# A change to a kernel

A Trainium2 kernel in raw Bass. Each change is traced through the code before it is run; then its result is given, and at the end why.

## The inputs

From the reference program:

~~~python
kernel_name = 'mk_conv_preact_d2_conv_nchw32_r4_a6f6dc'
_drawn_inputs = setup_inputs
def setup_inputs(seed: int=0):
    np.random.seed(seed)
    _w = jnp.asarray
    def _rec_inputs():
        import jax
        import jax.numpy as jnp
        _gk = jax.random.key(seed)
        x = -0.0003482 + 1 * jax.random.normal(jax.random.fold_in(_gk, 1), (16, 32, 48, 48), jnp.float32)
        return x
    x = _rec_inputs()
    def _L0_conv_setup():
        import jax, jax.numpy as jnp
        import numpy as np
        K = 9
        PAD = 4
        N_OUT, C_IN = (32, 32)
        def _gaussian_kernels(weight, k):
            sx, sy = (weight[..., 0], weight[..., 1])
            rad = weight[..., 2] / 180.0 * jnp.pi
            c, s = (jnp.cos(rad), jnp.sin(rad))
            sx2, sy2 = (sx * sx, sy * sy)
            a = c * c * sx2 + s * s * sy2
            b = c * s * (sx2 - sy2)
            d = s * s * sx2 + c * c * sy2
            det = a * d - b * b
            ia, ib, id_ = (d / det, -b / det, a / det)
            ax = jnp.arange(k, dtype=jnp.float32) - k // 2
            xx = ax[None, :]
            yy = ax[:, None]
            q = ia[..., None, None] * (xx * xx) + 2.0 * ib[..., None, None] * (xx * yy) + id_[..., None, None] * (yy * yy)
            ker = jnp.exp(-0.5 * q)
            return ker / jnp.sum(ker, axis=(-2, -1), keepdims=True)
        key = jax.random.key(seed)
        k1, k2, k3, k4, k5 = jax.random.split(key, 5)
        x = jax.random.normal(k1, (16, C_IN, 48, 48), jnp.float32)
        sx = jax.random.uniform(k2, (N_OUT, C_IN), jnp.float32, 0.2, 4.0)
        sy = jax.random.uniform(k3, (N_OUT, C_IN), jnp.float32, 0.2, 4.0)
        th = jax.random.uniform(k4, (N_OUT, C_IN), jnp.float32, 0.0, 2.0 * np.pi)
        weight = jnp.stack([sx, sy, th], axis=-1)
        bias = jax.random.normal(k5, (N_OUT,), jnp.float32) * 0.01
        return {'x': x, 'weight': weight, 'bias': bias}
    _L0_conv_all = _L0_conv_setup()
    _L0_conv_in = {k: v for k, v in _L0_conv_all.items() if k in ('weight', 'bias')}
    del _L0_conv_all
    def _L1_conv_setup():
        import jax, jax.numpy as jnp
        import numpy as np
        key = jax.random.key(seed)
        k1, k2 = jax.random.split(key)
        x = jax.random.normal(k1, (8, 32, 63, 63), dtype=jnp.float32)
        weight = jax.random.normal(k2, (32, 32, 5, 5), dtype=jnp.float32)
        return {'x': x, 'weight': weight}
    _L1_conv_all = _L1_conv_setup()
    _L1_conv_in = {k: v for k, v in _L1_conv_all.items() if k in ('weight',)}
    del _L1_conv_all
    return {'x': x, 'L0_conv_weight': _L0_conv_in['weight'], 'L0_conv_bias': _L0_conv_in['bias'], 'L1_conv_weight': _L1_conv_in['weight']}
def setup_inputs(seed=0):
    import zlib
    import numpy as np
    out = dict(_drawn_inputs(seed))
    spreads = {}
    factors = {'L0_conv_bias': 8.0}
    for name, (base, spread) in spreads.items():
        noise = np.random.default_rng([zlib.crc32(name.encode()), seed]).standard_normal(out[name].shape)
        drawn = base * np.exp(spread * noise) if base else spread * noise
        out[name] = jnp.asarray(drawn.astype(out[name].dtype))
    for name, factor in factors.items():
        out[name] = (out[name] * factor).astype(out[name].dtype)
    return out
~~~

## The kernel

This version passes the check below. Parts that the changes do not touch are left out, as marked.

~~~python
from contextlib import ExitStack
import numpy as np
import concourse.bass as bass
from concourse import mybir
ALU = mybir.AluOpType
ACT = mybir.ActivationFunctionType
AX_X = mybir.AxisListType.X
F32 = mybir.dt.float32
F16 = mybir.dt.float16
BF16 = mybir.dt.bfloat16
I32 = mybir.dt.int32
P = 128
B, C, H, W = 16, 32, 48, 48
RB = P // C
T = H // RB
IMG = 2
NP = B // IMG
NQ = NP // 2
QI = 2 * IMG
ROW = IMG * W
PAIR = T * ROW
GROUPS = 16
N_GROUP = (C // GROUPS) * H * W
K1, K2 = 9, 5
PAD1 = 4
G1 = 3
KB1, KB2 = 3, 2
NE = KB1 * RB
NW2 = KB2 * RB
OUTN = 384
# ... lines 31 to 39 left out
X_SCALE = 64.0
W_SCALE = 4096.0
W2_SCALE = W_SCALE / P
UNIT = 1.0 / (X_SCALE * W_SCALE)
FIRST1 = (-2.0 / 9.0 * UNIT, UNIT / 180.0, UNIT / 180.0)
EVEN_ROWS = ((1.0, 1.0, 1.0), (1.0, 4.0, 16.0), (32.0, 8.0, 2.0))
ODD_ROWS = ((1.0, 1.0, 1.0), (2.0, 8.0, 32.0), (16.0, 4.0, 1.0))
OUT_FACTORS = (1 / 2, -1 / 2, 1.0, -1.0)
NF = len(OUT_FACTORS)
EPS = 1e-5
ROUND = 12582912.0
ROOT_BITS = float(0x5F3759DF + 6 * 2**23)
TWO_PI = 6.2831850
SMALL = 10
WARMING = 13
ZDMA = 6
BANKS1 = (0, 1, 2, 3, 4, 0, 1, 5)
BANKS2 = ((6, 2, 3, 0), (1, 4, 5, 6))
def table_constants():
# ... lines 59 to 64 left out
    fac = np.tile(np.array(OUT_FACTORS) / (X_SCALE * W_SCALE), (P, 1))
    return np.concatenate([yy, yy * yy, mask, gm, fac], axis=1).astype(np.float32)
def build(nc, x, w0, bias, w1, tables, out):
    with ExitStack() as ctx:
        def sb(name, shape, dt=F32):
            return ctx.enter_context(nc.sbuf_tensor(name, shape, dt))
        def sem(name):
            return ctx.enter_context(nc.semaphore(name))
        X = sb("X", [P, NP * PAIR])
        P1 = sb("P1", [P, NT1, ROWS1 * ROW])
        NZ, NPAD = (T + 1) * ROW, (T + 1) * ROW2
        work = sb("work", [P, 6 * K1 * P])
        Z = [work[:, b * NZ:(b + 1) * NZ] for b in range(2)]
# ... lines 78 to 80 left out
        SLOT = {1: 0, 2: 1, 3: 2, 4: 3, 5: 4, 6: 5}
# ... lines 82 to 93 left out
        sums = {c: sb(f"sums{c}", [P, 2 * QI]) for c in (1, 2)}
# ... lines 95 to 112 left out
        ca = s32_1[:, 0:4, :]
        def ca_rows(k):
            return ca[:, k - 1, :].rearrange("p (e o) -> p e o", o=C)
        ak = sb("ak", [P, 4, C])
        arg = sb("arg", [P, K1, NE * C])
# ... lines 118 to 130 left out
        banks = ctx.enter_context(nc.psum_tensor("banks", [P, 8, 512], F32))
        STAT = {1: banks[:, 7, 0:2 * QI], 2: banks[:, 7, 2 * QI:4 * QI]}
        WMEAN = banks[:, 7, 4 * QI:4 * QI + 1]
        READS = ((1, 0), (1, 1), "mean", (1, 2), (2, 0), (1, 3), (2, 1), (2, 2), (2, 3))
        x_loaded = [sem(f"x_loaded{i}") for i in range(B)]
        tab_loaded = sem("tab_loaded")
        prm_loaded = sem("prm_loaded")
# ... lines 138 to 142 left out
        stage_zero = sem("stage_zero")
        consts_set = sem("consts_set")
        ones_set = sem("ones_set")
        sums_done = {c: sem(f"sums{c}_done") for c in (1, 2)}
        stat_mm = sem("stat_mm")
        stat_read = sem("stat_read")
        small = {c: sem(f"small{c}") for c in (1, 2)}
# ... lines 150 to 159 left out
        out_done = {c: sem(f"out{c}_done") for c in (1, 2)}
        dve_w = sem("dve_w")
        exponents_pool = sem("exponents_pool")
# ... lines 163 to 172 left out
        def image(n, i):
            return pair(n).rearrange("p (t m x) -> p t m x", t=T, m=IMG)[:, :, i, :]
# ... lines 175 to 196 left out
        def out2(n, k):
            return pair(n).rearrange("p (t y) -> p t y", y=ROW)[:, k:k + 3 * M2 + 1:M2, :]
        def tiled2(v):
            return v.rearrange("p (t y) -> p t y", t=TILES2)
# ... lines 201 to 210 left out
        def per_chan(v):
            return v.unsqueeze(1).to_broadcast([P, NE, C])
        centre = arg[:, PAD1, :].rearrange("p (e o) -> p e o", o=C)
# ... lines 214 to 218 left out
        def flat2(v):
            return v.rearrange("p j e -> p (j e)")
        PADDED2 = ((1, 1 + W, 1, 0, W, 1), (0, W2, W2 - 1, 1, 3, 1), (W + 1, W + 3, 1, W - 2, W - 4, -1))
        block = ctx.enter_context(nc.Block())
        def wait(eng, s, v):
            if v <= 0:
                return
            eng.wait_ge(s, v)
        MARK = {}
# ... lines 228 to 272 left out
        def _(dve):
            count = [0]
            def done(ins):
                count[0] += 1
                ins.then_inc(dve_w, 1)
            def stage_end():
                dve.wait_ge(dve_w, count[0])
# ... lines 280 to 321 left out
            def exponents():
# ... lines 323 to 329 left out
                stage_end()
                MARK["centre"] = count[0]
                btf = bt[:, :, :].rearrange("p e o -> p (e o)")
                taps = iter(range(1 - PAD1, K1))
                def next_exponent():
                    t = next(taps, None)
                    if t is None:
                        return
                    if t < 0:
                        done(tt(ca_rows(-t), centre, per_chan(ak[:, -t - 1, :]), ALU.add))
                        MARK["offset", -t] = count[0]
                        return
                    if t == PAD1:
                        t = next(taps)
                    k = t - PAD1
                    if abs(k) == PAD1:
                        dve.wait_ge(exponents_pool, 2)
                    else:
                        dve.wait_ge(dve_w, MARK["offset", abs(k)])
                    done(stt(arg[:, t, :], btf, float(k), ca[:, abs(k) - 1, :], mul, ALU.add))
                    if t % 3 == 2:
                        MARK["exponents", t // 3] = count[0]
                first_stats(next_exponent)
                for _ in range(K1):
                    next_exponent()
            def kernel_group(g):
                dve.wait_ge(exp_done, g + 1)
                at = slice(3 * g, 3 * g + 3)
                done(tt(slot(2)[:, at, :], block1(0)[:, at, :], block1(2)[:, at, :], ALU.add))
                stage_end()
                done(tt(slot(1)[:, at, :], slot(2)[:, at, :], block1(1)[:, at, :], ALU.add))
                stage_end()
                done(nc.vector.tensor_reduce(ksg[:, g, :], slot(1)[:, at, :].rearrange("p k (r o) -> p o (k r)", o=C), AX_X, ALU.add))
                stage_end()
                if g > 0:
                    done(tt(ksum[:, :], ksg[:, 0, :] if g == 1 else ksum[:, :], ksg[:, g, :], ALU.add))
# ... lines 366 to 389 left out
            def layer2_largest():
                dve.wait_ge(stage_loaded, 16 * RB)
                done(nc.vector.tensor_reduce(wmax[:, :], stage[:, :, :].rearrange("p o e -> p (o e)"), AX_X, ALU.max,
                                             apply_absolute_value=True))
                MARK["largest2"] = count[0]
            def layer2_sums():
                dve.wait_ge(stage_loaded, 16 * RB)
                for i, op in ((1, ALU.add), (2, ALU.subtract)):
                    tt(w2_at(i), block2(0), block2(1), op).then_inc(sums2_ready, 1)
# ... lines 399 to 410 left out
            def low_layer2():
                dve.wait_ge(sums2_ready, 2)
                dve.wait_ge(ends2_ready, 2)
                for k, i in enumerate(S2):
                    dve.wait_ge(wh2_done, k + 1)
                    stt(wl[2][:, i, :], flat2(g2t[:, i, :, :]), wsc[:, 0:1], wh[2][:, i, :], ALU.mult,
                        ALU.subtract).then_inc(wl2_done, 1)
            def first_stats(fill):
                mean, ex2 = mom[1][:, 0, :], mom[1][:, 1, :]
                steps = [0]
                def landed(ins):
                    steps[0] += 1
                    ins.then_inc(first_step_done, 1)
                    fill()
                    dve.wait_ge(first_step_done, steps[0])
                dve.wait_ge(stat_mm, 1)
                landed(nc.vector.tensor_copy(mom[1][:, :, :].rearrange("p a b -> p (a b)"), STAT[1]))
                landed(stt(msq[1][:, :], mean, -1.0, mean, ALU.mult, ALU.mult))
                landed(tt(var[1][:, :], ex2, msq[1][:, :], ALU.add))
                landed(ts(vare[1][:, :], var[1][:, :], 0.0, EPS, ALU.max, ALU.add))
                landed(ts(rcp[1][:, :].bitcast(I32), vare[1][:, :].bitcast(I32), -0.5, ROOT_BITS, ALU.mult, ALU.add))
                for _ in range(3):
                    landed(stt(msq[1][:, :], vare[1][:, :], -0.5 / (X_SCALE * X_SCALE), rcp[1][:, :], ALU.mult, ALU.mult))
                    landed(tt(var[1][:, :], msq[1][:, :], rcp[1][:, :], ALU.mult))
                    landed(stt(rcp[1][:, :], var[1][:, :], 1.5, rcp[1][:, :], ALU.add, ALU.mult))
                nc.vector.tensor_copy(gsc[1][:, :], rcp[1][:, :]).then_inc(small[1], SMALL - 1)
                stt(gof[1][:, :], mean, -1.0, rcp[1][:, :], ALU.mult, ALU.mult).then_inc(small[1], 1)
            def small_stats(c, n):
                at = READS.index((c, n)) + 1
                dve.wait_ge(stat_mm, at)
                wait(dve, norm_done[c], QI * n)
                nc.vector.tensor_copy(mom[c][:, :, :].rearrange("p a b -> p (a b)"), STAT[c]).then_inc(stat_read, 1)
                mean, ex2 = mom[c][:, 0, :], mom[c][:, 1, :]
                dve.wait_ge(stat_read, at - 1)
                at = SMALL * n
                stt(msq[c][:, :], mean, -1.0, mean, ALU.mult, ALU.mult).then_inc(small[c], 2)
                dve.wait_ge(small[c], at + 2)
                tt(var[c][:, :], ex2, msq[c][:, :], ALU.add).then_inc(small[c], 1)
                dve.wait_ge(small[c], at + 3)
                ts(vare[c][:, :], var[c][:, :], 0.0, EPS, ALU.max, ALU.add).then_inc(small[c], 1)
                dve.wait_ge(std_done[c], n + 1 if c == 2 else n)
                nc.vector.reciprocal(rcp[c][:, :], std[c][:, :]).then_inc(small[c], 1)
                dve.wait_ge(small[c], at + 5)
                stt(msq[c][:, :], vare[c][:, :], 1.0 / (X_SCALE * X_SCALE), rcp[c][:, :], ALU.mult, ALU.mult).then_inc(small[c], 1)
                dve.wait_ge(small[c], at + 6)
                tt(var[c][:, :], msq[c][:, :], rcp[c][:, :], ALU.mult).then_inc(small[c], 1)
                dve.wait_ge(small[c], at + 7)
                ts(msq[c][:, :], var[c][:, :], -0.5, 1.5, ALU.mult, ALU.add).then_inc(small[c], 1)
                dve.wait_ge(small[c], at + 8)
                tt(gsc[c][:, :], msq[c][:, :], rcp[c][:, :], ALU.mult).then_inc(small[c], 1)
                dve.wait_ge(small[c], at + 9)
                stt(gof[c][:, :], mean, -1.0, gsc[c][:, :], ALU.mult, ALU.mult).then_inc(small[c], 1)
# ... lines 463 to 466 left out
            def outer_sum1(qd):
                dve.wait_ge(norm_done[1], QI * (qd + 1))
                wait(dve, s_done[1], 8 * qd)
                part(tt(part_two("U"), d1_two(1), d1_two(5), ALU.add))
            def near1(qd):
                part(tt(part_two("A"), d1_two(1), d1_two(3), ALU.subtract))
# ... lines 473 to 477 left out
            def stream1(qd, i):
                wait(dve, hi_done[1], 8 * qd)
                wait(dve, lo_done[1], 8 * qd)
                if i in (1, 2):
                    parts_at(qd, 3)
                    ins = tt(s1_at(i), even("U"), odd("U"), ALU.add if i == 1 else ALU.subtract)
                elif i == 0:
                    parts_at(qd, 5)
                    ins = stt(s1_at(0), even("A"), -5.25, s1_at(0), ALU.mult, ALU.add)
                elif i == 7:
                    parts_at(qd, 6)
                    ins = stt(s1_at(7), odd("B"), -5.25, s1_at(7), ALU.mult, ALU.add)
                elif i in (3, 4):
                    parts_at(qd, 7)
                    ins = stt(s1_at(i), even("U"), 0.5, odd("U"), ALU.mult, ALU.add if i == 3 else ALU.subtract)
                else:
                    parts_at(qd, 8)
                    ins = stt(s1_at(i), odd("A"), 0.5 if i == 5 else -0.5, even("A"), ALU.mult, ALU.add)
                ins.then_inc(s_done[1], 1)
            def ends1(qd):
                wait(dve, hi_done[1], 8 * qd)
                wait(dve, lo_done[1], 8 * qd)
                part(tt(s1_at(0), d1(0), d1(6), ALU.subtract))
                part(tt(s1_at(7), d1(7), d1(1), ALU.subtract))
            def wide1(qd):
                parts_at(qd, 4)
                dve.wait_ge(s_done[1], 8 * qd + 2)
                part(stt(part_two("U"), part_two("B"), 4.0, part_two("A"), ALU.mult, ALU.add))
                dve.wait_ge(s_done[1], 8 * qd + 3)
                parts_at(qd, 7)
                part(stt(part_two("A"), part_two("A"), 4.0, part_two("B"), ALU.mult, ALU.add))
# ... lines 509 to 514 left out
            def streams2(n):
                dve.wait_ge(norm_done[2], IMG * (n + 1))
                wait(dve, hi_done[2], 4 * n)
                wait(dve, lo_done[2], 4 * n)
                tt(tiled2(s32_2[:, 1, :]), d2(n, 1), d2(n, 2), ALU.add).then_inc(s_done[2], 1)
                tt(tiled2(s32_2[:, 2, :]), d2(n, 2), d2(n, 1), ALU.subtract).then_inc(s_done[2], 1)
                tt(tiled2(s32_2[:, 0, :]), d2(n, 0), d2(n, 2), ALU.subtract).then_inc(s_done[2], 1)
                tt(tiled2(s32_2[:, 3, :]), d2(n, 1), d2(n, 3), ALU.subtract).then_inc(s_done[2], 1)
            def product1(k):
                return banks[:, BANKS1[k], 0:OUTN]
            def product2(n, k):
                return banks[:, BANKS2[n % 2][k], 0:OUTN]
            def middle1(qd, g):
                k, f = (1, 5, 7)[g], FIRST1[g]
                dve.wait_ge(conv_mm[1], 8 * qd + k + 1)
                dve.wait_ge(m_read[1], 3 * qd + g + 1)
                wait(dve, out_done[1], 20 * qd + (0, 8, 14)[g])
                stt(ps[1][:, :], product1(k), f, mb[1][:, :], ALU.mult, ALU.add).then_inc(mid_done[1], 1)
                stt(pd[1][:, :], product1(k), -f, mb[1][:, :], ALU.mult, ALU.add).then_inc(mid_done[1], 1)
            def rows1(qd, g):
                for which, src, factors in ((0, ps, EVEN_ROWS), (1, pd, ODD_ROWS)):
                    dve.wait_ge(mid_done[1], 6 * qd + 2 * g + which + 1)
                    for i in range(3):
                        k = 2 * i + which
                        if g > 0:
                            dve.wait_ge(out_done[1], 20 * qd + 8 if g == 1 else 20 * qd + 8 + 3 * which + i + 1)
                        stt(out1(qd, k), tiled1(src[1][:, :]), factors[g][i], out1(qd, k), ALU.mult, ALU.add).then_inc(out_done[1], 1)
            def end1(qd, k):
                row = 0 if k == 2 else M1 - 1
                dve.wait_ge(conv_mm[1], 8 * qd + k + 1)
                dve.wait_ge(out_done[1], 20 * qd + 6)
                stt(out1(qd, row), tiled1(product1(k)), UNIT, out1(qd, row), ALU.mult, ALU.add).then_inc(out_done[1], 1)
            def middle2(n):
                dve.wait_ge(conv_mm[2], 4 * n + 2)
                dve.wait_ge(m_read[2], n + 1)
                wait(dve, out_done[2], 5 * n)
                stt(ps[2][:, :], product2(n, 1), osc2[:, 0:1], mb[2][:, :], ALU.mult, ALU.add).then_inc(mid_done[2], 1)
                stt(pd[2][:, :], product2(n, 1), osc2[:, 1:2], mb[2][:, :], ALU.mult, ALU.add).then_inc(mid_done[2], 1)
            def rows2(n):
                for k, (src, m) in enumerate(((ps, 1), (pd, 2), (ps, 1))):
                    dve.wait_ge(mid_done[2], 2 * n + m)
                    tt(out2(n, k), out2(n, k), tiled2(src[2][:, :]), ALU.add).then_inc(out_done[2], 1)
            def end2(n, k):
                row = 0 if k == 2 else M2 - 1
                dve.wait_ge(conv_mm[2], 4 * n + k + 1)
                dve.wait_ge(out_done[2], 5 * n + (1 if k == 2 else 3))
                stt(out2(n, row), tiled2(product2(n, k)), osc2[:, k:k + 1], out2(n, row), ALU.mult, ALU.add).then_inc(out_done[2], 1)
            def streams1_near(qd):
                outer_sum1(qd)
                near1(qd)
                inner1(qd)
                far1(qd)
                stream1(qd, 1)
                stream1(qd, 2)
            def streams1_far(qd):
                ends1(qd)
                stream1(qd, 0)
                stream1(qd, 7)
                wide1(qd)
                for i in (3, 4, 5, 6):
                    stream1(qd, i)
            def low_halves(c, n, ks):
                for k in ks:
                    low_half(c, n, k)
            def first_quad():
                angles()
                covariance()
                exponents()
                for g in range(G1):
                    kernel_group(g)
                outer_sum1(0)
                near1(0)
# ... lines 587 to 595 left out
                low_kernel(0)
                dve.wait_ge(dve_w, MARK["block1"])
                made(2, block1(1), -2.0, slot(1), ALU.mult, ALU.add)
                low_half(1, 0, 1)
# ... lines 600 to 635 left out
                rows1(0, 0)
                end1(0, 2)
                end1(0, 3)
                streams1_near(1)
                low_halves(1, 1, range(2))
                middle1(0, 1)
                rows1(0, 1)
                layer2_largest()
                streams1_far(1)
                low_halves(1, 1, range(2, 4))
                middle1(0, 2)
                rows1(0, 2)
                low_halves(1, 1, range(4, 8))
                layer2_sums()
            def second_quad():
                layer2_scale()
                middle1(1, 0)
                rows1(1, 0)
                small_stats(1, 2)
                end1(1, 2)
                end1(1, 3)
                small_stats(2, 0)
                low_layer2()
                streams1_near(2)
                low_halves(1, 2, range(2))
                streams2(0)
                low_halves(2, 0, range(4))
                middle1(1, 1)
                rows1(1, 1)
                streams2(1)
                streams1_far(2)
                low_halves(1, 2, range(2, 6))
                middle1(1, 2)
                rows1(1, 2)
                low_halves(1, 2, range(6, 8))
            def evict2(n):
                middle2(n)
                rows2(n)
                end2(n, 2)
                end2(n, 3)
            def layer2_pairs(qd):
                evict2(2 * qd)
                evict2(2 * qd + 1)
            def step(qd):
                middle2(2 * qd - 4)
                rows2(2 * qd - 4)
                low_halves(2, 2 * qd - 3, range(4))
                end2(2 * qd - 4, 2)
                end2(2 * qd - 4, 3)
                if qd + 1 < NQ:
                    small_stats(1, qd + 1)
                small_stats(2, qd - 1)
                evict2(2 * qd - 3)
                streams2(2 * qd - 2)
                low_halves(2, 2 * qd - 2, range(4))
                middle1(qd, 0)
                rows1(qd, 0)
                end1(qd, 2)
                end1(qd, 3)
                if qd + 1 < NQ:
                    streams1_near(qd + 1)
                    low_halves(1, qd + 1, range(2))
                middle1(qd, 1)
                rows1(qd, 1)
                streams2(2 * qd - 1)
                if qd + 1 < NQ:
                    streams1_far(qd + 1)
                    low_halves(1, qd + 1, range(2, 6))
                middle1(qd, 2)
                rows1(qd, 2)
                if qd + 1 < NQ:
                    low_halves(1, qd + 1, range(6, 8))
            def last_steps():
                n = 2 * NQ - 4
                middle2(n)
                rows2(n)
                low_halves(2, n + 1, range(4))
                end2(n, 2)
                end2(n, 3)
                small_stats(2, NQ - 1)
                middle2(n + 1)
                rows2(n + 1)
                streams2(n + 2)
                end2(n + 1, 2)
                low_halves(2, n + 2, range(4))
                end2(n + 1, 3)
                streams2(n + 3)
                middle2(n + 2)
                rows2(n + 2)
                low_halves(2, n + 3, range(4))
                end2(n + 2, 2)
                end2(n + 2, 3)
                evict2(n + 3)
            first_quad()
            second_quad()
# ... lines 731 to 734 left out
        def _(act):
            for k in range(2, RB):
                act.dma_start(prm[k * C:(k + 1) * C], w0.rearrange("o c j -> c o j")).then_inc(prm_loaded, 16)
            act.dma_start(tab[:, :], tables).then_inc(tab_loaded, 16)
            def channel_sums(c, qd, images=range(QI)):
                if c == 2:
                    act.wait_ge(out_done[1], 20 * (qd + 1))
                if qd > 0:
                    act.wait_ge(stat_mm, READS.index((c, qd - 1)) + 1)
                waste = junk[:, c - 1, :].rearrange("p (t x) -> p t x", t=T)
                count = 2 * images[0]
                for i in images:
                    n, m = 2 * qd + i // IMG, i % IMG
                    if c == 1:
                        act.wait_ge(x_loaded[n * IMG + m], 16 * RB)
                    for kind, function in ((0, ACT.Identity), (1, ACT.Square)):
                        wait(act, sums_done[c], 2 * QI * qd + count)
                        col = QI * kind + i
                        nc.scalar.activation(waste, image(n, m), function,
                                             accum_out=sums[c][:, col:col + 1]).then_inc(sums_done[c], 1)
                        count += 1
            def standard_deviation(c, qd):
                act.wait_ge(small[c], SMALL * qd + 4)
                nc.scalar.activation(std[c][:, :], vare[c][:, :], ACT.Sqrt,
                                     scale=1.0 / (X_SCALE * X_SCALE)).then_inc(std_done[c], 1)
            def normalise1(qd):
                act.wait_ge(small[1], SMALL * (qd + 1))
                wait(act, s_done[1], 8 * qd)
                act.wait_ge(pads_zero, 2)
                for i in range(QI):
                    h, m = i // IMG, i % IMG
                    for t in range(TILES1):
                        dst = P1[:, TILES1 * h + t, :].rearrange("p (r m x) -> p r m x", m=IMG, x=W)[:, 1 - t:ROWS1 - t, m, :]
                        src = image(2 * qd + h, m)[:, (M1 - 1) * t:(M1 - 1) * t + ROWS1 - 1, :]
                        ins = nc.scalar.activation(dst, src, ACT.Identity, bias=gof[1][:, i:i + 1], scale=gsc[1][:, i:i + 1])
                    ins.then_inc(norm_done[1], 1)
            def normalise2(n):
                qd = n // 2
                act.wait_ge(small[2], SMALL * (qd + 1))
                act.wait_ge(z_loaded[n % 2], ZDMA * 16 * (n // 2 + 1))
                wait(act, s_done[2], 4 * (n - 1))
                for m in range(IMG):
                    i = (n % 2) * IMG + m
                    src = Z[n % 2].rearrange("p (t m x) -> p t m x", m=IMG, x=W)[:, :, m, :]
                    dst = P2[n % 2].rearrange("p (t m x) -> p t m x", m=IMG, x=W2)[:, :, m, :]
                    for d0, d1_, ds_, s0, s1, ss in PADDED2:
                        ins = nc.scalar.activation(dst[:, :, d0:d1_:ds_], src[:, :, s0:s1:ss], ACT.Identity,
                                                   bias=gof[2][:, i:i + 1], scale=gsc[2][:, i:i + 1])
                    ins.then_inc(norm_done[2], 1)
            def high_half(c, n, k):
                i = (S1 if c == 1 else S2)[k]
                per = 8 if c == 1 else 4
                act.wait_ge(s_done[c], per * n + k + 1)
                wait(act, conv_mm[c], per * (n - 1) + k + 1)
                src = s32_1[:, i, :] if c == 1 else s32_2[:, i, :]
                nc.scalar.copy(hi[c][:, i, :], src).then_inc(hi_done[c], 1)
            def high_halves(c, n, ks):
                for k in ks:
                    high_half(c, n, k)
            def read_m1(qd, g):
                k = (0, 4, 6)[g]
                act.wait_ge(conv_mm[1], 8 * qd + k + 1)
                wait(act, mid_done[1], 6 * qd + 2 * g)
                src = banks[:, BANKS1[k], 0:OUTN]
                nc.scalar.activation(mb[1][:, :], src, ACT.Identity, bias=bias_c[1 if g == 0 else 2][:, 0:1],
                                     scale=FIRST1[g]).then_inc(m_read[1], 1)
            def read_m2(n):
                act.wait_ge(conv_mm[2], 4 * n + 1)
                wait(act, mid_done[2], 2 * n)
                nc.scalar.activation(mb[2][:, :], banks[:, BANKS2[n % 2][0], 0:OUTN], ACT.Identity,
                                     bias=bias_c[2][:, 0:1], scale=osc2[:, 0:1]).then_inc(m_read[2], 1)
            def high_kernel(k):
                i = S1[k]
                dst = wh[1][:, i, :].rearrange("p (k e) -> p k e", k=K1)
                if k == 0:
                    for g in range(G1):
                        act.wait_ge(dve_w, MARK["weights1", g])
                        at = slice(3 * g, 3 * g + 3)
                        nc.scalar.copy(dst[:, at, :], weight1(i)[:, at, :]).then_inc(wh1_done, 1)
                else:
                    act.wait_ge(dve_w, MARK["weights", i])
                    nc.scalar.copy(dst, weight1(i)).then_inc(wh1_done, 1)
            def high_layer2():
                act.wait_ge(stage_loaded, 16 * RB)
                for b in range(KB2):
                    nc.scalar.copy(w2_at(3 * b), block2(b)).then_inc(ends2_ready, 1)
                act.wait_ge(dve_w, MARK["scale2"])
                act.wait_ge(sums2_ready, 2)
                act.wait_ge(ends2_ready, 2)
                for i in S2:
                    nc.scalar.mul(wh[2][:, i, :], flat2(g2t[:, i, :, :]), wsc[:, 0:1]).then_inc(wh2_done, 1)
            act.wait_ge(dve_w, MARK["angle"])
            nc.scalar.activation(sc[:, :, :], frac[:, :, :], ACT.Sin, scale=TWO_PI).then_inc(sin_done, 1)
            channel_sums(1, 0)
            act.wait_ge(consts_set, 1)
            nc.scalar.activation(warm[:, :], bias_c[2][:, :], ACT.Exp)
            for g in range(G1):
                act.wait_ge(dve_w, MARK["exponents", g])
                nc.scalar.activation(ker[:, 3 * g:3 * g + 3, :], arg[:, 3 * g:3 * g + 3, :], ACT.Exp).then_inc(exp_done, 1)
            normalise1(0)
            high_half(1, 0, 0)
# ... lines 836 to 850 left out
            high_half(1, 0, 6)
            high_kernel(5)
            standard_deviation(1, 1)
            normalise1(1)
            high_half(1, 0, 7)
            high_kernel(6)
            high_kernel(7)
            high_halves(1, 1, range(2))
            read_m1(0, 1)
            channel_sums(1, 2)
            high_halves(1, 1, range(2, 4))
            read_m1(0, 2)
            high_halves(1, 1, range(4, 8))
            read_m1(1, 0)
            standard_deviation(1, 2)
            channel_sums(2, 0)
            high_layer2()
            standard_deviation(2, 0)
            normalise1(2)
            normalise2(0)
            high_halves(1, 2, range(2))
            high_halves(2, 0, range(4))
            read_m1(1, 1)
            normalise2(1)
            channel_sums(1, 3)
            read_m1(1, 2)
            high_halves(1, 2, range(2, 8))
            for qd in range(2, NQ):
                read_m2(2 * qd - 4)
                high_halves(2, 2 * qd - 3, range(4))
                channel_sums(2, qd - 1)
                if qd + 1 < NQ:
                    standard_deviation(1, qd + 1)
                standard_deviation(2, qd - 1)
                read_m2(2 * qd - 3)
                normalise2(2 * qd - 2)
                if qd + 1 < NQ:
                    normalise1(qd + 1)
                high_halves(2, 2 * qd - 2, range(4))
                read_m1(qd, 0)
                normalise2(2 * qd - 1)
                if qd + 1 < NQ:
                    high_halves(1, qd + 1, range(2))
                read_m1(qd, 1)
                if qd + 1 < NQ:
                    high_halves(1, qd + 1, range(2, 6))
                read_m1(qd, 2)
                if qd + 1 < NQ:
                    high_halves(1, qd + 1, range(6, 8))
            n = 2 * NQ - 4
            read_m2(n)
            high_halves(2, n + 1, range(4))
            channel_sums(2, NQ - 1)
            standard_deviation(2, NQ - 1)
            read_m2(n + 1)
            normalise2(n + 2)
# ... lines 907 to 910 left out
            read_m2(n + 3)
            act.wait_ge(out_done[2], 5 * NP)
            for i in range(IMG):
                for k in range(RB // 2, RB):
                    act.dma_start(dram_rows(out, NP - 1, i, k), rows(NP - 1, i, k)).then_inc(stored, 16)
        @block.gpsimd
        def _(pool):
# ... lines 918 to 924 left out
            pool.wait_ge(tab_loaded, 16)
            pool.wait_ge(dve_w, MARK["quadratic"])
            tt(bt[:, :, :], per_row(yy_t), per_chan(q[:, 14, :]), ALU.mult).then_inc(exponents_pool, 1)
            pool.wait_ge(dve_w, MARK["centre"])
            tt(ca_rows(4), centre, per_chan(ak[:, 3, :]), ALU.add).then_inc(exponents_pool, 1)
        @block.tensor
        def _(pe):
            def bank7(key):
                at = READS.index(key)
                if at > 0:
                    pe.wait_ge(first_step_done, 1)
                wait(pe, stat_read, at - 1)
            def stats(c, qd):
                pe.wait_ge(sums_done[c], 2 * QI * (qd + 1))
                bank7((c, qd))
                nc.tensor.matmul(STAT[c], group_t, sums[c][:, :], start=True, stop=True).then_inc(stat_mm, 1)
            def weight_mean():
                pe.wait_ge(ones_set, 1)
                pe.wait_ge(dve_w, MARK["largest2"])
                bank7("mean")
                nc.tensor.matmul(WMEAN, ones[:, :], wmax[:, :], start=True, stop=True).then_inc(stat_mm, 1)
            def conv1(qd, k):
                i = S1[k]
# ... lines 948 to 967 left out
            GROUP_NEED = (2, 2, 3)
# ... lines 969 to 989 left out
            def layer1(qd, k):
                bank = BANKS1[k]
                if bank in held:
                    pe.wait_ge(*held[bank])
                conv1(qd, k)
                held[bank] = READ1[k](qd)
            def layer2(n, k):
                bank = BANKS2[n % 2][k]
                if bank in held:
                    pe.wait_ge(*held[bank])
                if n == 0:
                    pe.wait_ge(wh2_done, k + 1)
                    pe.wait_ge(wl2_done, k + 1)
                conv2(n, k)
                held[bank] = READ2[k](n)
            pe.wait_ge(tab_loaded, 16)
            stats(1, 0)
            pe.wait_ge(exp_done, G1)
            for _ in range(WARMING):
                nc.tensor.matmul(banks[:, 6, 0:P], group_t, group_t, start=True, stop=True)
# ... lines 1010 to 1012 left out
                    stats(1, 1)
            for k in range(8):
                layer1(1, k)
                if k == 0:
                    weight_mean()
                if k == 1:
                    stats(1, 2)
                if k == 3:
                    stats(2, 0)
            for qd in range(2, NQ):
                for k in range(4):
                    layer2(2 * qd - 4, k)
                if qd + 1 < NQ:
                    stats(1, qd + 1)
                stats(2, qd - 1)
                for k in range(4):
                    layer2(2 * qd - 3, k)
                for k in range(8):
                    layer1(qd, k)
            n = 2 * NQ - 4
            for k in range(4):
                layer2(n, k)
            stats(2, NQ - 1)
            for m in range(n + 1, NP):
                for k in range(4):
                    layer2(m, k)
def kernel(x, L0_conv_weight, L0_conv_bias, L1_conv_weight):
    import concourse.bacc as bacc
    from concourse.bass_utils import run_bass_kernel_spmd
    nc = bacc.Bacc("TRN2", target_bir_lowering=False, num_devices=1)
    arrays = {
        "x": np.ascontiguousarray(x),
        "w0": np.ascontiguousarray(L0_conv_weight),
        "bias": np.ascontiguousarray(L0_conv_bias),
        "w1": np.ascontiguousarray(L1_conv_weight),
        "tables": table_constants(),
    }
    args = [nc.dram_tensor(f"in_{k}", a.shape, mybir.dt.from_np(a.dtype), kind="ExternalInput").ap()
            for k, a in arrays.items()]
    out = nc.dram_tensor("out", (B, C, H, W), F32, kind="ExternalOutput").ap()
    build(nc, *args, out)
    r = run_bass_kernel_spmd(nc, [{f"in_{k}": a for k, a in arrays.items()}], core_ids=[0])
    return r.results[0]["out"]
~~~

## The check

Each version is built for the chip and then run in the instruction-level simulator with its race detector on. The run must end, and the outputs must be finite and agree with the reference within bounds. A version can fail by a data race, a semaphore race, a deadlock, NaN or inf, wrong values, a read of memory that it has not written, or a refusal by the build. The simulator fills memory that was never written with NaN and refuses most reads of bytes that still belong to an earlier tile.

## Change 1, to the kernel above

~~~diff
--- before.py
+++ after.py
@@ -4,7 +4,7 @@
 from concourse import mybir
 ALU = mybir.AluOpType
 ACT = mybir.ActivationFunctionType
-AX_X = mybir.AxisListType.X
+AX_X, AX_XY = mybir.AxisListType.X, mybir.AxisListType.XY
 F32 = mybir.dt.float32
 F16 = mybir.dt.float16
 BF16 = mybir.dt.bfloat16
@@ -131,7 +131,7 @@
         banks = ctx.enter_context(nc.psum_tensor("banks", [P, 8, 512], F32))
         STAT = {1: banks[:, 7, 0:2 * QI], 2: banks[:, 7, 2 * QI:4 * QI]}
         WMEAN = banks[:, 7, 4 * QI:4 * QI + 1]
-        READS = ((1, 0), (1, 1), "mean", (1, 2), (2, 0), (1, 3), (2, 1), (2, 2), (2, 3))
+        READS = ((1, 0), (1, 1), "mean", (2, 0), (1, 2), (1, 3), (2, 1), (2, 2), (2, 3))
         x_loaded = [sem(f"x_loaded{i}") for i in range(B)]
         tab_loaded = sem("tab_loaded")
         prm_loaded = sem("prm_loaded")
@@ -143,6 +143,7 @@
         stage_zero = sem("stage_zero")
         consts_set = sem("consts_set")
         ones_set = sem("ones_set")
+        plain_sums = sem("plain_sums")
         sums_done = {c: sem(f"sums{c}_done") for c in (1, 2)}
         stat_mm = sem("stat_mm")
         stat_read = sem("stat_read")
@@ -330,28 +331,19 @@
                 stage_end()
                 MARK["centre"] = count[0]
                 btf = bt[:, :, :].rearrange("p e o -> p (e o)")
-                taps = iter(range(1 - PAD1, K1))
-                def next_exponent():
-                    t = next(taps, None)
-                    if t is None:
-                        return
-                    if t < 0:
-                        done(tt(ca_rows(-t), centre, per_chan(ak[:, -t - 1, :]), ALU.add))
-                        MARK["offset", -t] = count[0]
-                        return
-                    if t == PAD1:
-                        t = next(taps)
+                for k in (3, 2, 1):
+                    done(tt(ca_rows(k), centre, per_chan(ak[:, k - 1, :]), ALU.add))
+                    MARK["offset", k] = count[0]
+                for t in range(K1):
                     k = t - PAD1
-                    if abs(k) == PAD1:
-                        dve.wait_ge(exponents_pool, 2)
-                    else:
-                        dve.wait_ge(dve_w, MARK["offset", abs(k)])
-                    done(stt(arg[:, t, :], btf, float(k), ca[:, abs(k) - 1, :], mul, ALU.add))
+                    if k != 0:
+                        if abs(k) == PAD1:
+                            dve.wait_ge(exponents_pool, 2)
+                        else:
+                            dve.wait_ge(dve_w, MARK["offset", abs(k)])
+                        done(stt(arg[:, t, :], btf, float(k), ca[:, abs(k) - 1, :], mul, ALU.add))
                     if t % 3 == 2:
                         MARK["exponents", t // 3] = count[0]
-                first_stats(next_exponent)
-                for _ in range(K1):
-                    next_exponent()
             def kernel_group(g):
                 dve.wait_ge(exp_done, g + 1)
                 at = slice(3 * g, 3 * g + 3)
@@ -415,13 +407,12 @@
                     dve.wait_ge(wh2_done, k + 1)
                     stt(wl[2][:, i, :], flat2(g2t[:, i, :, :]), wsc[:, 0:1], wh[2][:, i, :], ALU.mult,
                         ALU.subtract).then_inc(wl2_done, 1)
-            def first_stats(fill):
+            def first_stats():
                 mean, ex2 = mom[1][:, 0, :], mom[1][:, 1, :]
                 steps = [0]
                 def landed(ins):
                     steps[0] += 1
                     ins.then_inc(first_step_done, 1)
-                    fill()
                     dve.wait_ge(first_step_done, steps[0])
                 dve.wait_ge(stat_mm, 1)
                 landed(nc.vector.tensor_copy(mom[1][:, :, :].rearrange("p a b -> p (a b)"), STAT[1]))
@@ -559,6 +550,10 @@
                 dve.wait_ge(conv_mm[2], 4 * n + k + 1)
                 dve.wait_ge(out_done[2], 5 * n + (1 if k == 2 else 3))
                 stt(out2(n, row), tiled2(product2(n, k)), osc2[:, k:k + 1], out2(n, row), ALU.mult, ALU.add).then_inc(out_done[2], 1)
+            def last_plain_sum(i):
+                dve.wait_ge(out_done[1], 20 * NQ)
+                dve.wait_ge(stat_mm, READS.index((2, NQ - 2)) + 1)
+                nc.vector.tensor_reduce(sums[2][:, i:i + 1], image(2 * NQ - 2 + i // IMG, i % IMG), AX_XY, ALU.add).then_inc(plain_sums, 1)
             def streams1_near(qd):
                 outer_sum1(qd)
                 near1(qd)
@@ -580,6 +575,7 @@
                 angles()
                 covariance()
                 exponents()
+                first_stats()
                 for g in range(G1):
                     kernel_group(g)
                 outer_sum1(0)
@@ -636,94 +632,108 @@
                 rows1(0, 0)
                 end1(0, 2)
                 end1(0, 3)
+                middle1(0, 1)
                 streams1_near(1)
                 low_halves(1, 1, range(2))
-                middle1(0, 1)
                 rows1(0, 1)
-                layer2_largest()
-                streams1_far(1)
+                ends1(1)
+                stream1(1, 0)
+                stream1(1, 7)
                 low_halves(1, 1, range(2, 4))
                 middle1(0, 2)
                 rows1(0, 2)
+                layer2_largest()
+                wide1(1)
+                for i in (3, 4, 5, 6):
+                    stream1(1, i)
                 low_halves(1, 1, range(4, 8))
+            def second_quad():
                 layer2_sums()
-            def second_quad():
+                middle1(1, 0)
                 layer2_scale()
-                middle1(1, 0)
                 rows1(1, 0)
-                small_stats(1, 2)
                 end1(1, 2)
                 end1(1, 3)
                 small_stats(2, 0)
                 low_layer2()
-                streams1_near(2)
-                low_halves(1, 2, range(2))
                 streams2(0)
                 low_halves(2, 0, range(4))
                 middle1(1, 1)
                 rows1(1, 1)
+                small_stats(1, 2)
                 streams2(1)
-                streams1_far(2)
-                low_halves(1, 2, range(2, 6))
+                streams1_near(2)
+                low_halves(1, 2, range(2))
                 middle1(1, 2)
                 rows1(1, 2)
-                low_halves(1, 2, range(6, 8))
+                streams1_far(2)
+                low_halves(1, 2, range(2, 8))
             def evict2(n):
                 middle2(n)
                 rows2(n)
                 end2(n, 2)
                 end2(n, 3)
-            def layer2_pairs(qd):
-                evict2(2 * qd)
-                evict2(2 * qd + 1)
             def step(qd):
-                middle2(2 * qd - 4)
-                rows2(2 * qd - 4)
-                low_halves(2, 2 * qd - 3, range(4))
-                end2(2 * qd - 4, 2)
-                end2(2 * qd - 4, 3)
+                a, b = 2 * qd - 4, 2 * qd - 3
+                middle2(a)
+                rows2(a)
+                low_halves(2, b, range(2))
+                end2(a, 2)
+                low_halves(2, b, range(2, 4))
+                end2(a, 3)
+                middle2(b)
                 if qd + 1 < NQ:
                     small_stats(1, qd + 1)
+                rows2(b)
+                end2(b, 2)
+                end2(b, 3)
                 small_stats(2, qd - 1)
-                evict2(2 * qd - 3)
-                streams2(2 * qd - 2)
-                low_halves(2, 2 * qd - 2, range(4))
+                if qd + 1 < NQ:
+                    streams1_near(qd + 1)
                 middle1(qd, 0)
                 rows1(qd, 0)
+                streams2(a + 2)
+                low_halves(2, a + 2, range(4))
+                if qd + 1 < NQ:
+                    low_halves(1, qd + 1, range(2))
                 end1(qd, 2)
                 end1(qd, 3)
                 if qd + 1 < NQ:
-                    streams1_near(qd + 1)
-                    low_halves(1, qd + 1, range(2))
+                    streams1_far(qd + 1)
+                    low_halves(1, qd + 1, range(2, 4))
                 middle1(qd, 1)
                 rows1(qd, 1)
-                streams2(2 * qd - 1)
-                if qd + 1 < NQ:
-                    streams1_far(qd + 1)
-                    low_halves(1, qd + 1, range(2, 6))
+                streams2(b + 2)
+                if qd + 1 < NQ:
+                    low_halves(1, qd + 1, range(4, 6))
                 middle1(qd, 2)
                 rows1(qd, 2)
                 if qd + 1 < NQ:
                     low_halves(1, qd + 1, range(6, 8))
             def last_steps():
                 n = 2 * NQ - 4
+                for i in range(QI):
+                    last_plain_sum(i)
                 middle2(n)
                 rows2(n)
-                low_halves(2, n + 1, range(4))
+                low_halves(2, n + 1, range(2))
                 end2(n, 2)
+                low_halves(2, n + 1, range(2, 4))
                 end2(n, 3)
+                middle2(n + 1)
                 small_stats(2, NQ - 1)
-                middle2(n + 1)
                 rows2(n + 1)
                 streams2(n + 2)
+                low_halves(2, n + 2, range(2))
                 end2(n + 1, 2)
-                low_halves(2, n + 2, range(4))
+                low_halves(2, n + 2, range(2, 4))
                 end2(n + 1, 3)
                 streams2(n + 3)
                 middle2(n + 2)
                 rows2(n + 2)
-                low_halves(2, n + 3, range(4))
+                low_halves(2, n + 3, range(2))
                 end2(n + 2, 2)
+                low_halves(2, n + 3, range(2, 4))
                 end2(n + 2, 3)
                 evict2(n + 3)
             first_quad()
@@ -736,18 +746,19 @@
             for k in range(2, RB):
                 act.dma_start(prm[k * C:(k + 1) * C], w0.rearrange("o c j -> c o j")).then_inc(prm_loaded, 16)
             act.dma_start(tab[:, :], tables).then_inc(tab_loaded, 16)
-            def channel_sums(c, qd, images=range(QI)):
+            def channel_sums(c, qd, images=range(QI), shared=False):
                 if c == 2:
                     act.wait_ge(out_done[1], 20 * (qd + 1))
                 if qd > 0:
                     act.wait_ge(stat_mm, READS.index((c, qd - 1)) + 1)
                 waste = junk[:, c - 1, :].rearrange("p (t x) -> p t x", t=T)
-                count = 2 * images[0]
+                kinds = ((1, ACT.Square),) if shared else ((0, ACT.Identity), (1, ACT.Square))
+                count = len(kinds) * images[0]
                 for i in images:
                     n, m = 2 * qd + i // IMG, i % IMG
                     if c == 1:
                         act.wait_ge(x_loaded[n * IMG + m], 16 * RB)
-                    for kind, function in ((0, ACT.Identity), (1, ACT.Square)):
+                    for kind, function in kinds:
                         wait(act, sums_done[c], 2 * QI * qd + count)
                         col = QI * kind + i
                         nc.scalar.activation(waste, image(n, m), function,
@@ -825,9 +836,10 @@
                     nc.scalar.mul(wh[2][:, i, :], flat2(g2t[:, i, :, :]), wsc[:, 0:1]).then_inc(wh2_done, 1)
             act.wait_ge(dve_w, MARK["angle"])
             nc.scalar.activation(sc[:, :, :], frac[:, :, :], ACT.Sin, scale=TWO_PI).then_inc(sin_done, 1)
-            channel_sums(1, 0)
+            channel_sums(1, 0, range(3))
             act.wait_ge(consts_set, 1)
             nc.scalar.activation(warm[:, :], bias_c[2][:, :], ACT.Exp)
+            channel_sums(1, 0, range(3, 4))
             for g in range(G1):
                 act.wait_ge(dve_w, MARK["exponents", g])
                 nc.scalar.activation(ker[:, 3 * g:3 * g + 3, :], arg[:, 3 * g:3 * g + 3, :], ACT.Exp).then_inc(exp_done, 1)
@@ -851,56 +863,59 @@
             high_half(1, 0, 6)
             high_kernel(5)
             standard_deviation(1, 1)
-            normalise1(1)
             high_half(1, 0, 7)
             high_kernel(6)
             high_kernel(7)
+            normalise1(1)
+            read_m1(0, 1)
             high_halves(1, 1, range(2))
-            read_m1(0, 1)
-            channel_sums(1, 2)
+            read_m1(0, 2)
             high_halves(1, 1, range(2, 4))
-            read_m1(0, 2)
             high_halves(1, 1, range(4, 8))
             read_m1(1, 0)
-            standard_deviation(1, 2)
             channel_sums(2, 0)
             high_layer2()
             standard_deviation(2, 0)
-            normalise1(2)
             normalise2(0)
-            high_halves(1, 2, range(2))
             high_halves(2, 0, range(4))
             read_m1(1, 1)
+            channel_sums(1, 2)
             normalise2(1)
-            channel_sums(1, 3)
+            standard_deviation(1, 2)
+            normalise1(2)
             read_m1(1, 2)
-            high_halves(1, 2, range(2, 8))
+            high_halves(1, 2, range(8))
             for qd in range(2, NQ):
-                read_m2(2 * qd - 4)
-                high_halves(2, 2 * qd - 3, range(4))
+                a, b = 2 * qd - 4, 2 * qd - 3
+                read_m2(a)
+                high_halves(2, b, range(4))
+                if qd + 1 < NQ:
+                    channel_sums(1, qd + 1)
+                read_m2(b)
+                if qd + 1 < NQ:
+                    standard_deviation(1, qd + 1)
                 channel_sums(2, qd - 1)
-                if qd + 1 < NQ:
-                    standard_deviation(1, qd + 1)
                 standard_deviation(2, qd - 1)
-                read_m2(2 * qd - 3)
-                normalise2(2 * qd - 2)
+                read_m1(qd, 0)
                 if qd + 1 < NQ:
                     normalise1(qd + 1)
-                high_halves(2, 2 * qd - 2, range(4))
-                read_m1(qd, 0)
-                normalise2(2 * qd - 1)
+                normalise2(a + 2)
+                high_halves(2, a + 2, range(4))
                 if qd + 1 < NQ:
                     high_halves(1, qd + 1, range(2))
+                normalise2(b + 2)
+                if qd + 1 < NQ:
+                    high_halves(1, qd + 1, range(2, 4))
                 read_m1(qd, 1)
                 if qd + 1 < NQ:
-                    high_halves(1, qd + 1, range(2, 6))
+                    high_halves(1, qd + 1, range(4, 6))
                 read_m1(qd, 2)
                 if qd + 1 < NQ:
                     high_halves(1, qd + 1, range(6, 8))
             n = 2 * NQ - 4
             read_m2(n)
             high_halves(2, n + 1, range(4))
-            channel_sums(2, NQ - 1)
+            channel_sums(2, NQ - 1, shared=True)
             standard_deviation(2, NQ - 1)
             read_m2(n + 1)
             normalise2(n + 2)
@@ -935,7 +950,10 @@
                     pe.wait_ge(first_step_done, 1)
                 wait(pe, stat_read, at - 1)
             def stats(c, qd):
-                pe.wait_ge(sums_done[c], 2 * QI * (qd + 1))
+                shared = c == 2 and qd == NQ - 1
+                pe.wait_ge(sums_done[c], 2 * QI * (qd + 1) - (QI if shared else 0))
+                if shared:
+                    pe.wait_ge(plain_sums, QI)
                 bank7((c, qd))
                 nc.tensor.matmul(STAT[c], group_t, sums[c][:, :], start=True, stop=True).then_inc(stat_mm, 1)
             def weight_mean():
@@ -1013,29 +1031,29 @@
                     stats(1, 1)
             for k in range(8):
                 layer1(1, k)
-                if k == 0:
+                if k == 3:
                     weight_mean()
-                if k == 1:
+                if k == 4:
+                    stats(2, 0)
+                if k == 6:
                     stats(1, 2)
-                if k == 3:
-                    stats(2, 0)
             for qd in range(2, NQ):
                 for k in range(4):
                     layer2(2 * qd - 4, k)
-                if qd + 1 < NQ:
-                    stats(1, qd + 1)
-                stats(2, qd - 1)
                 for k in range(4):
                     layer2(2 * qd - 3, k)
+                    if k == 1 and qd + 1 < NQ:
+                        stats(1, qd + 1)
                 for k in range(8):
                     layer1(qd, k)
+                    if k == 0:
+                        stats(2, qd - 1)
             n = 2 * NQ - 4
-            for k in range(4):
-                layer2(n, k)
-            stats(2, NQ - 1)
-            for m in range(n + 1, NP):
+            for m in range(n, NP):
                 for k in range(4):
                     layer2(m, k)
+                    if m == n + 1 and k == 0:
+                        stats(2, NQ - 1)
 def kernel(x, L0_conv_weight, L0_conv_bias, L1_conv_weight):
     import concourse.bacc as bacc
     from concourse.bass_utils import run_bass_kernel_spmd
~~~

### Trace

1. The hunks, in order.
- `AX_XY` is added.
- `READS` puts (2,0) before (1,2), which shifts the wait numbers on `stat_mm` and `stat_read` for PSUM bank 7.
- A semaphore `plain_sums` is added.
- `exponents` loses the interleaved `next_exponent`. `first_stats` loses `fill` and is called after `exponents()`.
- `last_plain_sum(i)` makes DVE write `sums[2][:, i:i+1]`.
- The DVE order changes in `first_quad`, `second_quad`, `step` and `last_steps`.
- `channel_sums` gains `shared`. The first ACT sums are split 3+1 around the warming Exp.
- The ACT order changes from `standard_deviation(1, 1)` to the end of the qd loop. In the tail only `shared=True` is added.
- PE moves `weight_mean` and the `stats` calls, and the last `stats` waits on `plain_sums`.

2. Exponents. Do the same taps get written? k=3,2,1 write `ca_rows(3..1)`, and each sets an offset mark. t=0..8 skips k=0, whose row is `centre` itself. t=0 and t=8 wait `exponents_pool` 2. The marks fall at t=2, 5 and 8, and `count[0]` covers each group. Pool's `ca_rows(4)` depends on `MARK["centre"]`, set before. This closes.

3. `first_stats` after `exponents`. It waits `stat_mm` 1, which needs `sums_done[1]` 8 on PE. ACT gives six increments from `range(3)` and two from `range(3, 4)`, where `count = 2*3 = 6` is the value already reached. The ACT Exps wait only on DVE marks that precede `first_stats`. Each `landed` still waits for its own step. No cycle here.

4. `READS` against PE order, with NQ=4. PE issues (1,0), (1,1), mean after layer1(1,3), (2,0) after layer1(1,4), (1,2) after layer1(1,6), (1,3) after layer2(1,1), (2,1) after layer1(2,0), (2,2) after layer1(3,0), and (2,3) after layer2(5,0). That is the new tuple. DVE reads, after (1,0) in `first_stats`: (1,1), mean in `layer2_scale`, (2,0), (1,2), (1,3), (2,1), (2,2), (2,3), the same order. `bank7` for index i waits `stat_read` i-1, the previous read. The Trainium skill forbids two engines in one PSUM bank and quadrant at once. The `bank7` wait keeps the next matmul behind the read, provided that the unseen part of `layer2_scale` counts its read of the mean, as the following waits need.

5. First quad. `middle1(0, 1)` now precedes `streams1_near(1)`. It needs `m_read[1]` 2, that is `read_m1(0, 1)`, which ACT now does after `normalise1(1)`. That needs `small[1]` 20 and `s_done[1]` 8. `small_stats(1, 1)` is in an omitted stretch, but must precede `streams1_near(1)`, and no printed line from `rows1(0, 0)` to there holds it, so it comes earlier. `out_done[1]` is 8 after `rows1(0,0)` and two ends. The next ACT items are high halves 0 and 1 (`s_done` 9, 10 from `streams1_near(1)`), then `read_m1(0, 2)` with `mid_done` 4 from `middle1(0,1)`. All are already issued or reachable.

6. Splitting `streams1_far(1)`. Does `wide1` still follow stream 0, which reads A? The order is `ends1`, stream 0, stream 7, then `wide1`, whose wait `8 * qd + 3` stands. Only convolution evictions and `layer2_largest` come between. `weight_mean` after layer1(1,3) follows `layer2_largest` without blocking layer1(1,0..3), which have their streams by then.

7. Second quad. DVE `middle1(1,0)` needs `conv_mm` 10 and `m_read` 4; ACT `read_m1(1,0)` comes before `channel_sums(2,0)`. `small_stats(2,0)` needs `stat_mm` 4, met by `sums_done[2]` 8. `small_stats(1,2)` needs `stat_mm` 5: ACT has run `channel_sums(1,2)` after `read_m1(1,1)`. It then needs `std_done[1]` 2, behind `normalise2(1)`, whose inputs are `small[2]` 10 and the Z load. The Z load's issue lines are left out and unchanged. No printed wait points back.

8. `step(2)`, a=0, b=1. ACT: `read_m2(0)`, high halves of pair 1, `channel_sums(1,3)`, `read_m2(1)`, then `standard_deviation(1,3)` and (2,1). DVE: `middle2(0)`, `rows2(0)`, ends, `middle2(1)` on `m_read[2]` 2, then `small_stats(1,3)`. Here `read_m2(b)` precedes both standard deviations, so `middle2(b)` ahead of `small_stats` is served. `small_stats(2,1)` gets `stat_mm` 7 after layer1(2,0), whose bank 0 was freed by `end2(0,3)`. `streams1_near(3)` needs `norm_done[1]` 16, from `normalise1(3)` after `read_m1(2,0)`. High halves of (1,3) need `conv_mm[1]` 17 and up, from layer1(2,k). `step(3)` runs alike, ending with `out_done[1]` 80.

9. `last_plain_sum`. Can the reduce race the former use of `sums[2]`? It waits `stat_mm` READS.index((2,2))+1 = 8, so the matmul that read the old columns is complete, and `out_done[1]` 80 covers the image. VectorE may read and write SBUF fp32, and [P,T,W] reduced over XY gives [P,1]. ACT writes columns 4..7 only, taking `sums_done[2]` from 24 to 28. PE waits 32-4 = 28 and `plain_sums` 4. The counts agree.

10. `last_steps`, n=4. Does the order of step 8 hold in the tail? ACT's tail, untouched but for `shared`, reads: `read_m2(n)`, `high_halves(2, n + 1, range(4))`, `channel_sums(2, NQ - 1, shared=True)`, `standard_deviation(2, NQ - 1)`, `read_m2(n + 1)`. DVE now reads: `end2(n, 3)`, `middle2(n + 1)`, `small_stats(2, NQ - 1)`.

`middle2(5)` waits `dve.wait_ge(m_read[2], n + 1)` with n=5, so 6. `read_m2` runs for pairs 0..4 give 5; the sixth comes only from `read_m2(5)`. On ACT that stands behind `standard_deviation(2, 3)`, which waits `small[2]` at `SMALL * 3 + 4` = 34.

`small[2]` is 30 after the quads 0..2, and its remaining printed increments come from `small_stats(2, 3)`, which DVE issues after `middle2(5)`. DVE waits for ACT and ACT for DVE.

11. Can anything else break that cycle? Each engine has its own instruction stream, as the Trainium skill's architecture page states, and ACT's runs in order, so the later `read_m2(5)` cannot overtake the wait at 34. PE can finish stats(2,3), yet neither counter belongs to it. Before the change `small_stats(2, NQ - 1)` stood ahead of `middle2(n + 1)`, which fed the standard deviation first.

12. Weighing. The sums, bank-7 order and middle schedule close on their counts. The tail cycle depends on no timing: `m_read[2]` stays at 5 and `small[2]` at 30 on every schedule. No earlier fault was found, so the forecast is a run that stops in a deadlock near the end.

Verdict before the run: it deadlocks (chance of passing: 3 in 100).

### Result

The version deadlocked.

~~~text
DeadlockException: Deadlock detected!
simulate(): machine quiescent with 6 timeline(s) still parked — deadlock:
  Core 0: DVE waits for ACT, ACT waits for DVE.
  Core 0: DVE is stuck at I-1226 (EventSemaphore, just before kernel.py:542): m_read2 (Sem149) is 5 and must be >= 6. ACT I-1834 (Activation, kernel.py:815) would add 1, but comes 2 instructions after I-1831, where ACT is stuck; 2 more instructions would add to it.
  Core 0: ACT is stuck at I-1831 (Activation, kernel.py:769): small2 (Sem133) is 30 and must be >= 34. DVE I-1233 (TensorScalarPtr, kernel.py:437) would add 2, but comes 6 instructions after I-1226, where DVE is stuck; 8 more instructions would add to it.
  Core 0: PE is stuck at I-3368 (EventSemaphore, just before kernel.py:998): out2_done (Sem153) is 25 and must be >= 30. DVE I-1251 (TensorTensor, kernel.py:547) would add 1, but comes 15 instructions after I-1226, where DVE is stuck; 14 more instructions would add to it.
  Core 0: PL is stuck at I-3525 (EventSemaphore, just after kernel.py:944): barrier_Pool_Activation_PE_DVE_SP_gather (Sem96) is 0 and must be >= 4. ACT I-3516 (Drain, just after kernel.py:930) would add 1, but comes 42 instructions after I-1831, where ACT is stuck; 3 more instructions would add to it.
  Core 0: SP is stuck at I-235 (DMACopy, kernel.py:251): out2_done (Sem153) is 25 and must be >= 30. DVE I-1251 (TensorTensor, kernel.py:547) would add 1, but comes 15 instructions after I-1226, where DVE is stuck; 14 more instructions would add to it.
~~~

## Trying a fix

Step 10 found it: `middle2(5)` is DVE stuck with `m_read2` 5 of 6, and `standard_deviation(2, 3)` is ACT stuck with `small2` 30 of 34. Issuing `read_m2(n + 1)` first on ACT, as the loop does, keeps DVE's new order.

~~~diff
--- before.py
+++ after.py
@@ -917,6 +917,6 @@
             high_halves(2, n + 1, range(4))
             channel_sums(2, NQ - 1, shared=True)
+            read_m2(n + 1)
             standard_deviation(2, NQ - 1)
-            read_m2(n + 1)
             normalise2(n + 2)
             high_halves(2, n + 2, range(4))
~~~

`read_m2(5)` needs `conv_mm[2]` 21 and `mid_done[2]` 10, both reachable without `small_stats(2, 3)`; `stats(2, NQ - 1)` gets its sums from ACT and DVE work issued earlier. `m_read[2]` then reaches 6, DVE proceeds, and `small[2]` reaches 34. No count changes. The remaining risk is the unrun tail: low halves split around `end2`, and left-out ACT lines. Passing is likely. Chance of passing: 89 in 100.

The patched version passed the check.

The run confirms that the one swap on ACT ends the tail deadlock and that no second fault follows under the check; the patched version was not run on a chip. It cures the cycle, and DVE's new order stays. The moved read waits for no convolution that the statistics do not already follow: `stats(2, NQ - 1)` comes after `layer2(5, 0)`, which `read_m2(5)` needs. The other place to mend is DVE's tail, at the price of that part of the change.

## Why change 1 failed

The rule is that an in-order stream must not wait for an increment that another has queued behind a wait which only a later instruction of the first can meet: `read_m2` feeds `middle2`, and `small_stats` feeds and awaits `standard_deviation`. Before the change both tails took the statistics first, which protected them. The Trainium skill's hang guide lists an unsatisfiable set of semaphore waits as a cause of hangs. With one in-order stream per engine, a chip would hang too (not run).

The trace in hindsight. Step 10 decided it, and step 11 rightly found nothing that breaks the cycle.

Step 6 is false in "Only convolution evictions and `layer2_largest` come between": `low_halves(1, 1, range(2, 4))` also stands there, before `middle1(0, 2)`. Step 3 is too wide in "The ACT Exps wait only on DVE marks": the warming Exp, which now stands ahead of `channel_sums(1, 0, range(3, 4))`, waits on `consts_set`, whose increment is in left-out lines. The verdict does not rest on either.

Steps 4, 5 and 7 lean on left-out lines: the mean's read in `layer2_scale`, the place of `small_stats(1, 1)`, and the Z loads. The run reached the tail, and the patched version passed, so no stall hides there.

To carry over. When one engine's calls are reordered and the other engine's tail is left as it was, list both tails side by side and check, for each wait, that its increment is not queued behind a wait that the first engine feeds only after the wait being checked.
